# A change to a kernel

A Trainium2 kernel in Tile. Each change is traced through the code before it is run; then its result is given, and at the end why.

## The inputs

The reference program's inputs, by name, type and shape:

~~~text
L0_attn_hidden_states: float32 [16, 512, 128]
L0_attn_w_attn: float32 [384, 128]
L0_attn_b_attn: float32 [384]
L0_attn_w_proj: float32 [128, 128]
L0_attn_b_proj: float32 [128]
L0_ffn_Wg: float32 [128, 8]
L0_ffn_bg: float32 [8]
L0_ffn_W1: float32 [8, 128, 512]
L0_ffn_b1: float32 [8, 512]
L0_ffn_W2: float32 [8, 512, 128]
L0_ffn_b2: float32 [8, 128]
L1_attn_w_Q: float32 [128, 128]
L1_attn_w_K: float32 [128, 128]
L1_attn_w_V: float32 [128, 128]
L1_ffn_w_gate: float32 [352, 128]
L1_ffn_w_up: float32 [352, 128]
L1_ffn_w_down: float32 [128, 352]
~~~

## The kernel

This version passes the check below. Parts that the changes do not touch are left out, as marked.

~~~python
import math
from contextlib import ExitStack
import concourse.bass as bass
import concourse.tile as tile
from concourse import mybir
from concourse._compat import with_exitstack
F32 = mybir.dt.float32
BF16 = mybir.dt.bfloat16
I32 = mybir.dt.int32
F32R = mybir.dt.float32r
AF = mybir.ActivationFunctionType
ALU = mybir.AluOpType
AX = mybir.AxisListType
PSUM = bass.MemoryType.PSUM
P = 128
H = 16
D = 8
# ... lines 18 to 49 left out
):
    nc = tc.nc
    B, S, E = x_in.shape
    NC = S // P
    NE, _, DFF = w1.shape
    NF = DFF // P
    TS = 512
    CAP = B * S + TS
    NT = 2 * B * S // TS + NE - 1
    ROW = E + 3
    I = w_gate.shape[0]
    SCALE = float(D) ** -0.5
    cp = ctx.enter_context(tc.tile_pool(name="const", bufs=1))
    cst = cp.tile([P, C_END], F32, name="cst")
    nc.sync.dma_start(out=cst, in_=consts)
    ident = cst[:, C_ID : C_ID + P]
    xs = []
# ... lines 67 to 74 stand in the diff
    nc.scalar.dma_start(out=bqk_sb, in_=bqk)
    bv_sb = cp.tile([E, 1], F32, name="bv_sb")
    nc.scalar.dma_start(out=bv_sb, in_=bv.rearrange("o e -> e o"))
    wproj_sb = cp.tile([E, E], F32, name="wproj_sb")
    nc.scalar.dma_start(out=wproj_sb, in_=wproj)
    bproj_sb = cp.tile([1, E], F32, name="bproj_sb")
    nc.scalar.dma_start(out=bproj_sb, in_=bproj)
    wg_sb = cp.tile([E, NE], F32, name="wg_sb")
    nc.gpsimd.dma_start(out=wg_sb, in_=wg)
    bg_bc = cp.tile([P, 1, NE], F32, name="bg_bc")
    nc.gpsimd.dma_start(out=bg_bc[:, 0, :], in_=bg.partition_broadcast(P))
# ... lines 86 to 88 left out
    IC = 4
    IP = I // IC
# ... lines 91 to 97 left out
    nc.vector.tensor_copy(
        mask_bf, cst[:, C_MQ : C_MQ + P].unsqueeze(1).to_broadcast([P, 2, P])
# ... lines 100 to 109 left out
    slots = cp.tile([P, B, 2, NC], I32, name="slots")
# ... lines 111 to 115 left out
    rev = cst[:, C_REV : C_REV + NE].unsqueeze(1)
    first = cp.tile([P, NE], F32, name="first")
    nc.vector.tensor_scalar(
        first, cst[:, C_REV : C_REV + NE], -float(CAP), float(NE * CAP), ALU.mult, ALU.add
    )
    free = cp.tile([P, NE], F32, name="free")
    nc.vector.tensor_copy(free, first)
    last = {}
    def in_order(ins, queue="pe", passing=False):
        if queue in last:
            tc.add_manual_dep(
                ins.ins, last[queue].name,
                mybir.DependencyInfo(
                    mybir.DependencyClass.NoSync, mybir.DependencyReason.DATA
                ),
                reason="in_order",
            )
        if not passing:
            last[queue] = ins.ins
        return ins
    class Lane:
        def __init__(self, engine, queue):
            self.engine, self.queue = engine, queue
        def __getattr__(self, name):
            f = getattr(self.engine, name)
            def call(*args, **kw):
                ins = f(*args, **kw)
                return in_order(ins, self.queue) if self.queue in strict else ins
# ... lines 144 to 149 stand in the diff
        def stats():
            t = pool.tile([P, NC, 6], F32, tag="ln_st", name="ln_st")
            for c in range(NC):
                vec.bn_stats(t[:, c, :], xb[:, c, :])
            st["t"] = t
        def moments():
            mv = pool.tile([P, NC, 2], F32, tag="ln_mv", name="ln_mv")
            for c in range(NC):
                vec.bn_aggr(mv[:, c, :], st["t"][:, c, :])
            ve = pool.tile([P, NC], F32, tag="ln_ve", name="ln_ve")
# ... lines 160 to 166 stand in the diff
                nm, st["mv"][:, :, 0], -1.0, st["rstd"], ALU.mult, ALU.mult
            )
            st["nm"] = nm
        def apply(part):
            if part == 0:
                st["to"] = (
                    pool.tile([P, NC, E], F32, tag="xn", name="xn") if xn is None else xn()
                )
            to = st["to"]
            for c in range(NC // 2 * part, NC // 2 * (part + 1)):
                act.activation(
                    to[:, c, 0:E], xb[:, c, :], AF.Identity,
# ... lines 179 to 185 stand in the diff
        mv = pool.tile([P, NC, 2], F32, tag="ln_mv", name="ln_mv")
        for c in range(NC):
            ins = nc.vector.bn_stats(st[:, c, :], xb[:, c, :])
            if turns:
                in_order(ins, queue="dve")
        for c in range(NC):
            nc.vector.bn_aggr(mv[:, c, :], st[:, c, :])
        ve = pool.tile([P, NC], F32, tag="ln_ve", name="ln_ve")
        nc.vector.tensor_scalar(ve, mv[:, :, 1], EPS, None, ALU.add)
        rstd = pool.tile([P, NC], F32, tag="ln_rstd", name="ln_rstd")
        in_order(nc.gpsimd.tensor_tensor(rstd, ve, mhalf, ALU.pow), queue="pool")
        nm = pool.tile([P, NC], F32, tag="ln_nm", name="ln_nm")
        nc.vector.tensor_scalar(nm, mv[:, :, 0], -1.0, None, ALU.mult)
        if xn is None:
            xn = pool.tile([P, NC, E], F32, tag="xn", name="xn")
        if by_act:
            nc.vector.tensor_tensor(nm, nm, rstd, ALU.mult)
            for c in range(NC):
                nc.scalar.activation(
                    xn[:, c, 0:E], xb[:, c, :], AF.Identity,
                    bias=nm[:, c : c + 1], scale=rstd[:, c : c + 1],
                )
            return xn
        for c in range(NC):
            ins = (by or nc.gpsimd).tensor_scalar(
                xn[:, c, 0:E],
                xb[:, c, :],
                nm[:, c : c + 1],
                rstd[:, c : c + 1],
                ALU.add,
                ALU.mult,
            )
            if by is None:
                in_order(ins, queue="pool")
        return xn
    def mm(out, lhsT, rhs, start=True, stop=True):
        return in_order(nc.tensor.matmul(out, lhsT, rhs, start=start, stop=stop))
    def turn_to(out, src):
        return in_order(nc.tensor.transpose(out, src, ident))
    def transposed(pool, psum, src, tag, copy):
        ps = psum("ps_t")
        for c in range(NC):
            turn_to(ps[:, c * P : (c + 1) * P], src[:, c, 0:P])
        dst = pool.tile([P, S], F32, tag=tag, name=tag)
        copy(dst, ps)
        return dst
    def table(name, shape, dtype=F32):
        return cp.tile(shape, dtype, name=name)
    steps = table("steps", [P, 1, NT], I32)
    nc.gpsimd.iota(steps, pattern=[[0, 1], [1, NT]], base=0, channel_multiplier=0)
# ... lines 236 to 240 left out
    held = table("held", [P, NE, 1])
# ... lines 242 to 263 left out
    def plan_tiles(pool):
# ... lines 265 to 280 left out
        vec.tensor_tensor(
            past, stept.to_broadcast(wide), sofar.unsqueeze(1).to_broadcast(wide), ALU.is_ge
        )
        vec.tensor_reduce(kth, past, AX.X, ALU.add)
        vec.tensor_tensor(
            past, past, level.rearrange("p k o -> p o k").to_broadcast(wide), ALU.mult
        )
        vec.tensor_reduce(spot, past, AX.X, ALU.add)
        vec.tensor_tensor(spot, stept, spot, ALU.subtract)
        wide = [P, NT, NE]
        vec.tensor_tensor(
            has[:, 0], owned.rearrange("p e o -> p o e").to_broadcast(wide),
            kth.to_broadcast(wide), ALU.is_gt,
        )
        v = summed(has, NE, lambda u, i, j: has[:, u, :, i:j])
        vec.tensor_tensor(has[:, v], has[:, v], spot.to_broadcast(wide), ALU.is_le)
        vec.tensor_reduce(who, has[:, v], AX.X, ALU.add)
        vec.tensor_scalar(code, who[:, :, 0], -1.0, float(NE), ALU.mult, ALU.add)
        vec.tensor_tensor(
            has[:, 1 - v], rev.to_broadcast(wide), code.unsqueeze(2).to_broadcast(wide),
# ... lines 301 to 303 left out
        vec.tensor_tensor(
            mine, has[:, 1 - v], held.rearrange("p e o -> p o e").to_broadcast(wide), ALU.mult
        )
        vec.tensor_reduce(spot, mine, AX.X, ALU.add)
        vec.tensor_scalar(spot, spot, -float(TS), 0.0, ALU.add, ALU.max)
        vec.tensor_scalar(kth, kth, float(TS), None, ALU.mult)
        vec.tensor_tensor(row, kth[:, :, 0], spot[:, :, 0], ALU.min)
        vec.scalar_tensor_tensor(row, who[:, :, 0], float(CAP), row, ALU.mult, ALU.add)
        vec.tensor_copy(plan[:, 0, :], row[0:1, :])
        vec.tensor_scalar(who, who, float(NE - 1), None, ALU.min)
        vec.tensor_copy(plan[:, 1, :], who[0:1, :, 0])
    def clear(e):
        nc.sync.dma_start(
# ... lines 317 to 323 stand in the diff
            t = pool.tile([P, 2 * NC, n], dtype, tag=tag, name=tag, bufs=1)
            return t[:, 0:M, :]
        def bc(t):
            return t.to_broadcast([P, M, NE])
        revs = rev.to_broadcast([P, M, NE])
        def rows_tile(u):
            st[u] = pool.tile([P, NC, ROW], F32, tag="xg", name="xg", bufs=3)
# ... lines 331 to 356 stand in the diff
            eq = small("g_eq")
            vec.tensor_tensor(eq, p, bc(m), ALU.is_equal)
            vec.tensor_tensor(eq, eq, revs, ALU.mult)
            st["m", k], st["eq"] = m, eq
        def placed(k):
            r = small(f"g_r{k}", 1)
            vec.tensor_reduce(r, st["eq"], AX.X, ALU.max)
            oh = small(f"g_oh{k}")
            vec.tensor_tensor(oh, revs, bc(r), ALU.is_equal)
            st["r", k], st["o", k] = r, oh
        def first_of_two():
            marked(st["lg"], 1)
            placed(1)
        def second_of_two():
# ... lines 371 to 378 stand in the diff
            vec.tensor_tensor(d, st["m", 2], st["m", 1], ALU.subtract)
            act.activation(d, d, AF.Exp)
            st["both"], st["d"] = t, d
        def place():
            t = st["both"]
            ps = for_dve("ps_n")[:, 0, 0 : (M + 1) * NE]
            mm(ps[:, 0 : M * NE], tri[:, 0, :], t.rearrange("p m e -> p (m e)"), stop=False)
            p3 = ps.rearrange("p (m e) -> p m e", e=NE)
            for m in range(M):
                n = max(M - 1 - m, 1)
                mm(
                    p3[:, m + 1 : m + 1 + n, :], tri[:, 1 if m + 1 < M else 2, :],
                    t[:, m : m + 1, :].to_broadcast([P, n, NE]),
# ... lines 392 to 394 left out
        def taken():
            p3 = st["p3"]
            pos = small("g_eq")
            vec.tensor_tensor(pos, p3[:, 0:M, :], free.unsqueeze(1).to_broadcast([P, M, NE]), ALU.add)
            vec.tensor_tensor(free, pos[:, M - 1, :], p3[:, M, :], ALU.add)
            st["pos"] = pos
        def slot(k):
            o = st["o", k]
            vec.tensor_tensor(o, o, st["pos"], ALU.mult)
            r = small(f"g_at{k}", 1)
            vec.tensor_reduce(r, o, AX.X, ALU.add)
            vec.tensor_copy(
                slots[:, b0 : b0 + NG, k - 1, :], r.rearrange("p (u c) o -> p u (c o)", u=NG)
            )
        def shares():
            d = st["d"]
            w = small("g_w", 1)
            vec.tensor_scalar(w, d, 1.0, None, ALU.add)
            vec.reciprocal(w, w)
            vec.tensor_tensor(d, d, w, ALU.mult)
            st["w"] = w
        def fill(u):
            w, d = st["w"], st["d"]
            at = slice(u * NC, (u + 1) * NC)
            to = st[u]
            vec.tensor_tensor(to[:, :, E + 1 : E + 2], w[:, at], d[:, at], ALU.subtract)
            vec.tensor_copy(to[:, :, E + 2 : E + 3], d[:, at])
            vec.tensor_copy(to[:, :, E : E + 1], st["r", 1][:, at])
        def send(u, k, c):
            ins = in_order(nc.gpsimd.indirect_dma_start(
                out=x_rows[:, :],
                out_offset=bass.IndirectOffsetOnAxis(
                    ap=slots[:, b0 + u, k, c : c + 1], axis=0
                ),
                in_=st[u][:, c, :],
                in_offset=None,
            ), queue="pool", passing=True)
# ... lines 432 to 446 stand in the diff
        actx = ExitStack()
        front = actx.enter_context(tc.tile_pool(name=f"attn{layer}", bufs=2))
        pool = front
        keep = actx.enter_context(tc.tile_pool(name=f"keep{layer}", bufs=1))
        dram = actx.enter_context(
            tc.tile_pool(name=f"dram{layer}", bufs=2, space=bass.MemoryType.DRAM)
        )
        ps_s = actx.enter_context(tc.tile_pool(name=f"ps_s{layer}", bufs=2, space=PSUM))
        ring = {}
        def own_ring():
            ps_c = actx.enter_context(tc.tile_pool(name=f"ps_c{layer}", bufs=4, space=PSUM))
            ring["act"] = lambda name: ps_c.tile([P, S], F32, tag="c", name=name)
        if causal:
            own_ring()
        NP = 8
        NHF = 4
        NQK = 4
        def for_dve(name):
            return ps_s.tile([P, 2, S], F32, tag="s", name=name)
        def for_act(name):
            return ring["act"](name)
        wp = keep.tile([E, 2, E], F32, name="wp")
        def weights_turned():
            for t in range(2):
                vec.tensor_copy(
                    wp[:, t, :].rearrange("e (j d p) -> e j d p", j=2, d=D),
                    w_sb[:, t * E : (t + 1) * E].rearrange("e (j p d) -> e j d p", j=2, d=D),
                )
        if causal:
            bp = keep.tile([E, 2], F32, name="bp")
            for j in range(2):
                nc.sync.dma_start(
                    out=bp[64 * j : 64 * (j + 1), :],
                    in_=bqk[64 * j : 64 * (j + 1), :].rearrange("(p d) t -> d p t", d=D),
# ... lines 481 to 492 stand in the diff
            vec.tensor_scalar(pat, pat, -1.0, None, ALU.mult)
        zrow = dram.tile([4, 1, NC, P], F32, name="zrow", tag="zrow", bufs=1)
        nc.sync.dma_start(
            out=zrow[:, 0], in_=zeros[0:4, :, 0:P].to_broadcast([4, NC, P])
        )
        qs, ks, vas = [], [], []
        def strips(n):
            q = keep.tile([P, NHF, S], F32R, name=f"q{n}")
            in_order(nc.gpsimd.memset(q.bitcast(F32), 0.0), queue="pool")
            k = keep.tile([P, NHF, S], F32R, name=f"k{n}")
            vec.tensor_copy(
                k.rearrange("p n s -> p (n s)"), pat.to_broadcast([P, NHF * S])
            )
            qs.append(q)
            ks.append(k)
        def value_columns(n):
            va = keep.tile([P, NC, H, 32], F32, name=f"va{n}")
            in_order(nc.gpsimd.memset(va, 0.0), queue="pool")
            in_order(nc.gpsimd.memset(va[:, :, :, D : D + 1], 1.0), queue="pool")
# ... lines 512 to 517 stand in the diff
            def norm():
                st["xn"] = layernorm(front, b, turns=True)
            def turn():
                st["xnT"] = transposed(front, for_act, st["xn"], "xnT", act.copy)
            def split(t):
                if causal:
                    if t == 0:
                        st["ps"] = for_dve("ps_qk")
                    ps = st["ps"][:, t, :]
                else:
                    ps = for_act("ps_qk")
                mm(ps, wp[:, t, :], st["xnT"])
                hi = front.tile([P, S], F32R, tag="hi", name=f"hi{t}")
                lo = front.tile([P, S], F32R, tag="lo", name=f"lo{t}")
                st["split", t] = ps, hi, lo
                if causal:
                    return
                full = front.tile([P, S], F32, tag="full", name=f"full{t}", bufs=1)
                nc.scalar.copy(full, ps)
                nc.scalar.copy(hi, ps)
                in_order(
                    nc.gpsimd.tensor_tensor(lo, full, hi.bitcast(F32), ALU.subtract),
                    queue="pool",
# ... lines 541 to 545 left out
            def low(t):
                ps, hi, lo = st["split", t]
                vec.scalar_tensor_tensor(
                    lo, ps, bp[:, t : t + 1], hi.bitcast(F32), ALU.add, ALU.subtract
                )
                parted(t)
            def parted(t):
                parts = []
                for u, part in enumerate(st["split", t][1:]):
                    d = dram.tile([P, S], F32, tag=f"d{t}{u}", name=f"d{t}{u}")
                    nc.sync.dma_start(out=d, in_=part.bitcast(F32))
                    parts.append(d.rearrange("(a p) n -> a p n", p=NP))
                st[t] = parts
            def spread(hf):
                n = (2 * b + hf) % NQK
                cols = slice(NHF * hf, NHF * (hf + 1))
                for dst, parts, order in ((qs[n], st[0], (0, 0, 1, 1)), (ks[n], st[1], (0, 1, 0, 1))):
                    for c in range(4):
                        ins = nc.sync.dma_start(
                            out=dst[c::D].bitcast(F32), in_=parts[order[c]][:, cols, :]
                        )
                if b < 2 and causal:
                    in_order(ins, queue="sp")
                nc.sync.dma_start(out=qs[n][SM::SM_STEP].bitcast(F32), in_=zrow.rearrange("l o c p -> l o (c p)").to_broadcast([4, NHF, S]))
# ... lines 570 to 600 stand in the diff
            )
        def strip(j):
            return slice(64 * j, 64 * (j + 1))
        def row_max(b, g, c, pairs):
            hv = halves[b, g // 2]
            n = (c + 1) * P if causal else S
            ps = for_dve("ps_max")
            p0 = 2 * (g % 2) + pairs[0]
            m = len(pairs)
            for u in range(m):
                for j in range(2):
                    r = strip(j)
                    mm(
                        ps[:, j, u * n : (u + 1) * n],
                        hv["q"][r, p0 + u, c * P : (c + 1) * P], hv["k"][r, p0 + u, 0:n],
                        start=u == 0, stop=not causal,
                    )
            s4 = ps[:, :, 0 : m * n].rearrange("p j (u n) -> p j u n", u=m)
            if causal:
                for j in range(2):
                    mm(s4[:, j, :, n - P : n], ident_bf, mask_bf[:, 0:m, :], start=False)
            in_order(
                nc.vector.tensor_reduce(hv["mx"][:, c, :, p0 : p0 + m], s4, AX.X, ALU.max),
                queue="dve",
            )
        def part_max(b, hf):
            hv = halves[b, hf]
            ml = front.tile([P, NC, 2, 2, NHF], F32R, tag="ml", name="ml")
            vec.tensor_copy(ml[:, :, :, 0, :], hv["mx"])
            vec.tensor_tensor(
                ml[:, :, :, 1, :], hv["mx"], ml[:, :, :, 0, :].bitcast(F32), ALU.subtract
            )
            hv["ml"] = ml
        def put_max(b, hf):
            hv = halves[b, hf]
            ml = hv.pop("ml")
            ps = for_act("ps_mx")
            flat = ml.rearrange("p c j l n -> p c (j l n)").bitcast(F32)
            R = 4 * NHF
            for c in range(NC):
                turn_to(ps[0:R, c * P : (c + 1) * P], flat[:, c, :])
# ... lines 642 to 647 left out
        def main_parts(b, g):
            hv = halves[b, g // 2]
            va = state[b]["va"]
            pts = {}
            acc = {}
            def score(kc, pairs):
# ... lines 654 to 665 left out
                for j, ps in enumerate(tiles):
                    pt = pool.tile([P, S], F32, tag="pt", name="pt", bufs=12)
                    act.activation(pt[:, 0 : m * n], ps[:, 0 : m * n], AF.Exp, scale=SCALE)
                    if causal:
                        head = pt[:, 0 : m * n].rearrange("p (u n) -> p u n", u=m)[:, :, 0:P]
                        in_order(
# ... lines 672 to 675 left out
                            queue="pool",
# ... lines 677 to 679 left out
            def attend(kc):
                if kc == 0:
                    acc[0] = for_act("ps_av")
                av = acc[0]
                q0 = kc * P if causal else 0
                for i in range(2):
                    for j in range(2):
                        s = 2 * j + i
                        mm(
                            av[32 * s : 32 * (s + 1), q0:S],
                            va[:, kc, NP * j + 2 * g + i, :],
                            pts.pop((kc, i, j)),
                            start=kc == 0, stop=kc == NC - 1,
                        )
            def leave():
                t = pool.tile([P, S], F32, tag="av_sb", name="av_sb")
                act.copy(t, acc.pop(0))
                return t
            return score, attend, leave
        def divide(b, g, t):
            st = state[b]
            if g == 0:
                st["at"] = pool.tile([P, NC, E], F32, tag="at", name="at")
            ps = for_dve("ps_d")[:, 0, :]
            for c in range(NC):
                cols = slice(c * P, (c + 1) * P)
                turn_to(ps[:, cols], t[:, cols])
            p3 = ps.rearrange("p (n k) -> p n k", k=32)
            rec = pool.tile([P, NC * 4, 1], F32, tag="rec", name="rec")
            vec.reciprocal(rec, p3[:, :, D : D + 1])
            at = st["at"].rearrange("p c (j n d) -> p (c j) (n d)", j=2, d=D)
            vec.tensor_tensor(
                at[:, :, 2 * D * g : 2 * D * (g + 1)].rearrange("p m (i d) -> p m i d", d=D),
                p3[:, :, 0:D].rearrange("p (m i) d -> p m i d", i=2),
                rec.rearrange("p (m i) o -> p m i o", i=2).to_broadcast([P, NC * 2, 2, D]),
                ALU.mult,
            )
        def turn_back(b):
            if causal:
                state[b]["aT"] = transposed(pool, for_act, state[b]["at"], "aT", act.copy)
        def finish(b):
            at = state[b]["at"]
# ... lines 722 to 732 stand in the diff
                ), queue="pool")
            del state[b]
        LEAD = 3
        G = 4
        groups = [(b, g) for b in range(B) for g in range(G)]
        def parts(blocks):
            return [(0, 1)] if causal and 2 * blocks * P <= S else [(0,), (1,)]
        def max_steps(n):
# ... lines 741 to 747 left out
        def max_done(n, step=None):
            if n < len(groups) and n % 2 == 1:
                at = groups[n][0], (n % G) // 2
                if step is None:
                    part_max(*at)
                    put_max(*at)
                else:
                    soon.setdefault(step, []).append(lambda: part_max(*at))
                    later.setdefault(step, []).append(lambda: put_max(*at))
        soon, later, last_of = {}, {}, {}
        ahead = {}
        if causal:
            pro = {b: prologue(b) for b in range(3)}
# ... lines 761 to 789 stand in the diff
                for fs in max_steps(n):
                    for f in fs:
                        f()
                if n == 2:
                    value_columns(2)
                    run(2, "stats", "moments")
                max_done(n)
            for b in range(2, B):
                if b not in pro:
# ... lines 799 to 808 stand in the diff
        else:
            for b in range(2, B):
                later.setdefault(NC * (G * b - 6) - 8, []).append(lambda b=b: collect(front, b))
            hooks = {}
            def between(i, part, f):
                def run(misc):
                    ring["act"] = misc
                    f()
                hooks.setdefault((i, part), []).append(run)
            def start(b, i):
                norm, turn, q, k, first, values, second = prologue(b)
                between(i, 2, lambda: collect(front, b))
                between(i + 3, 0, norm)
                for m, f in enumerate((turn, q, k, first)):
                    between(i + 4 + m // 2, 2 * (m % 2), f)
                return values, second
            for b in range(B):
                between(2 + 2 * b, 0, lambda b=b: places_back(front, b))
            between(0, 2, weights_turned)
            between(0, 2, pattern)
            for n in range(3):
                between(1 + n, 2, lambda n=n: strips(n))
            between(4, 2, lambda: value_columns(0))
            values, second = start(0, NE - 1)
            between(NE + 5, 0, values)
            between(NE + 5, 2, second)
# ... lines 835 to 839 left out
            values, second = start(1, 2 * NE - 1)
            moe(hooks)
            pool = actx.enter_context(tc.tile_pool(name="scores", bufs=2))
            keep = actx.enter_context(tc.tile_pool(name="keep", bufs=1))
            own_ring()
            value_columns(1)
            strips(3)
            value_columns(2)
            ahead[1], ahead[2] = values, second
        behind, left = [], []
        gate = {}
        def gate_after(b, step):
# ... lines 852 to 884 stand in the diff
                    if b == B - 2:
# ... lines 886 to 892 stand in the diff
        for n, (b, g) in enumerate(groups):
            nxt = n + LEAD
            if not causal and nxt % G == 1 and nxt // G + 1 < B:
                *first, second = prologue(nxt // G + 1)
                for m, f in enumerate(first):
                    ahead[NC * n + m] = f
                ahead[NC * (n + 2)] = second
            steps = max_steps(nxt)
            score, attend, leave = main_parts(b, g)
            for kc in range(NC):
                now = NC * n + kc
                maxima = steps.pop(0) if steps else []
                scores = [lambda u=u: score(kc, u) for u in parts(NC - kc)]
                for f in soon.pop(now, []):
                    f()
                if maxima:
                    maxima.pop(0)()
                scores.pop(0)()
                if now in ahead:
                    ahead.pop(now)()
                if kc == 2 and left:
                    bb, gg, t = left.pop(0)
# ... lines 915 to 923 stand in the diff
                    f()
                for f in last_of.pop(now, []):
                    f()
                while behind:
                    behind.pop(0)()
                behind.append(lambda kc=kc, f=attend: f(kc))
            behind.append(lambda b=b, g=g, f=leave: left.append((b, g, f())))
            max_done(nxt, NC * (n + 1))
        while behind:
            behind.pop(0)()
        for bb, gg, t in left:
            divide(bb, gg, t)
            if gg == G - 1:
                turn_back(bb)
                finish(bb)
                if causal:
                    gate_after(bb, NC * len(groups))
        for step in sorted({*soon, *later, *last_of}):
            for when in (soon, later, last_of):
# ... lines 943 to 947 left out
    def quantized(pool, src, parts, n, dst, width=None, bufs=None):
# ... lines 949 to 959 left out
        nc.vector.tensor_reduce(mx, blocks(src), AX.X, ALU.max, apply_absolute_value=True)
        sc = small("q_sc")
        nc.vector.tensor_scalar(sc, mx, 1.0 / 6.0, 1e-12, ALU.mult, ALU.max)
# ... lines 963 to 979 left out
    def places_back(pool, b):
# ... lines 981 to 1022 left out
        at = pool.tile(few, F32, tag="pb_at", name="pb_at", bufs=1)
# ... lines 1024 to 1039 left out
    def moe(hooks):
# ... lines 1041 to 1047 left out
        tiles = {}
        def load(i):
            at = nc.sync.value_load(
# ... lines 1051 to 1108 left out
        def ffn_weights():
            parts_ = {}
            def lead(name, w):
                raw = pool.tile([IP, IC, E], F32, tag="raw_w", name="raw_w", bufs=1)
# ... lines 1113 to 1130 left out
            def trail():
                raw = pool.tile([E, I], F32, tag="raw_w", name="raw_d", bufs=1)
# ... lines 1133 to 1172 left out
    def gated_ffn():
        fctx = ExitStack()
        pool = fctx.enter_context(tc.tile_pool(name="ffn", bufs=2))
        ps_g = fctx.enter_context(tc.tile_pool(name="ps_gu", bufs=2, space=PSUM))
        ps_m = fctx.enter_context(tc.tile_pool(name="ps_mf", bufs=3, space=PSUM))
        ps_o = fctx.enter_context(tc.tile_pool(name="ps_of", bufs=1, space=PSUM))
        def misc(name):
            return ps_m.tile([P, S], F32, tag="m", name=name)
        st = {}
        def enter(b):
            xn = layernorm(pool, b, by_act=True)
# ... lines 1184 to 1190 left out
        def hidden(b):
            xqT = transposed(pool, misc, st[b], "xqT", nc.scalar.copy)
            h = pool.tile([P, NC, I], F32, tag="hid", name="hid", bufs=3)
            for c in range(NC):
                cols = slice(c * P, (c + 1) * P)
# ... lines 1196 to 1205 left out
        def leave(b):
# ... lines 1207 to 1214 left out
            for c in range(NC):
                cols = slice(c * P, (c + 1) * P)
# ... lines 1217 to 1221 left out
            xf = xs[b].rearrange("p c e -> p (c e)")
# ... lines 1223 to 1250 left out
def kernel(**inputs):
# ... lines 1252 to 1256 left out
    E = x.shape[-1]
# ... lines 1258 to 1282 left out
    for name, a in host.items():
        a = np.ascontiguousarray(a)
        arrays[f"in_{name}_dram"] = a
        args.append(
            nc.dram_tensor(
# ... lines 1288 to 1290 left out
    args.append(nc.dram_tensor("out_0_dram", x.shape, F32, kind="ExternalOutput").ap())
# ... lines 1292 to 1295 left out
~~~

## The check

Each version is built for the chip and then run in the instruction-level simulator with its race detector on. The run must end, and the outputs must be finite and agree with the reference within bounds. A version can fail by a data race, a semaphore race, a deadlock, NaN or inf, wrong values, a read of memory that it has not written, or a refusal by the build. The simulator fills memory that was never written with NaN and refuses most reads of bytes that still belong to an earlier tile. Tile gives a tile its slot at its first write; tiles of one tag take their slots in the order in which the code first writes them, while other ready work may be reordered; a deadlock over slots is found when the kernel is built.

## Change 1, to the kernel above

~~~diff
--- before.py
+++ after.py
@@ -67,8 +67,7 @@
     xs = [cp.tile([P, NC, E], F32, name=f"x{b}") for b in range(B)]
     def fetch(b):
         return nc.sync.dma_start(out=xs[b], in_=x_in[b].rearrange("(c p) e -> p c e", p=P))
-    for b in range(2):
-        fetch(b)
+    fetch(0)
     wqkv_sb = cp.tile([E, 3 * E], F32, name="wqkv_sb")
     nc.scalar.dma_start(out=wqkv_sb, in_=wqkv)
     bqk_sb = cp.tile([E, 2], F32, name="bqk_sb")
@@ -144,6 +143,7 @@
             return call
     strict = set()
     vec, act = Lane(nc.vector, "dve"), Lane(nc.scalar, "act")
+    gps = Lane(nc.gpsimd, "pool")
     def layernorm_steps(pool, b, xn=None):
         xb = xs[b]
         st = {}
@@ -160,7 +160,23 @@
             vec.tensor_scalar(ve, mv[:, :, 1], EPS, None, ALU.add)
             rstd = pool.tile([P, NC], F32, tag="ln_rstd", name="ln_rstd")
             in_order(nc.gpsimd.tensor_tensor(rstd, ve, mhalf, ALU.pow), queue="pool")
-            st["mv"], st["rstd"] = mv, rstd
+            st["mv"], st["rstd"], st["ve"] = mv, rstd, ve
+        def spread_of(tag):
+            std = pool.tile([P, NC], F32, tag=tag, name=tag)
+            in_order(nc.gpsimd.tensor_tensor(std, st["ve"], st["rstd"], ALU.mult), queue="pool")
+            st["std"] = std
+        def negate():
+            nm = pool.tile([P, NC], F32, tag="ln_nm", name="ln_nm")
+            vec.tensor_scalar(nm, st["mv"][:, :, 0], -1.0, None, ALU.mult)
+            st["nm"] = nm
+        def apply_all():
+            to = pool.tile([P, NC, E], F32, tag="xn", name="xn")
+            for c in range(NC):
+                in_order(nc.gpsimd.tensor_scalar(
+                    to[:, c, :], xb[:, c, :], st["nm"][:, c : c + 1], st["rstd"][:, c : c + 1],
+                    ALU.add, ALU.mult,
+                ), queue="pool")
+            st["to"] = to
         def shift():
             nm = pool.tile([P, NC], F32, tag="ln_nm", name="ln_nm")
             vec.scalar_tensor_tensor(
@@ -179,7 +195,10 @@
                     bias=st["nm"][:, c : c + 1], scale=st["rstd"][:, c : c + 1],
                 )
             return to
-        return stats, moments, shift, lambda: apply(0), lambda: apply(1)
+        return dict(
+            stats=stats, moments=moments, shift=shift, apply0=lambda: apply(0),
+            apply1=lambda: apply(1), spread_of=spread_of, negate=negate, apply_all=apply_all,
+        ), st
     def layernorm(pool, b, xn=None, by_act=False, by=None, turns=False):
         xb = xs[b]
         st = pool.tile([P, NC, 6], F32, tag="ln_st", name="ln_st")
@@ -317,7 +336,7 @@
             out=rows_of(x_rows, slice(e * CAP, e * CAP + TS)),
             in_=zeros.to_broadcast([P, TS // P, ROW]),
         )
-    def gate_steps(pool, for_act, for_dve, b0, NG):
+    def gate_steps(pool, for_dve, b0, NG, bias_gate):
         M = NG * NC
         st = {}
         def small(tag, n=NE, dtype=F32):
@@ -331,26 +350,13 @@
             return st[u]
         def norm(u):
             return layernorm_steps(pool, b0 + u, lambda: rows_tile(u))
-        def turned(u):
-            st["xnT"] = transposed(pool, for_act, st[u], "xnT", act.copy)
-        def logits(u, part):
-            xnT = st["xnT"]
-            if u == 0 and part == 0:
+        def logits(u, lane, rstd, raw):
+            if u == 0:
                 st["lg"] = small("g_lg")
-            if part == 0:
-                st["ps"] = for_dve("ps_g")[:, 0, 0 : NC * NE]
-            for c in range(NC // 2 * part, NC // 2 * (part + 1)):
-                mm(
-                    st["ps"][:, c * NE : (c + 1) * NE], xnT[:, c * P : (c + 1) * P], wg_sb,
-                    start=c == 0, stop=c == NC - 1,
-                )
-        def logits_out(u):
-            vec.tensor_tensor(
-                st["lg"][:, u * NC : (u + 1) * NC, :],
-                st.pop("ps").rearrange("p (c e) -> p c e", e=NE),
-                bg_bc.to_broadcast([P, NC, NE]),
-                ALU.add,
-            )
+            lg = st["lg"][:, u * NC : (u + 1) * NC, :]
+            lane.tensor_tensor(lg, raw, bias_gate.to_broadcast([P, NC, NE]), ALU.add)
+            lane.tensor_tensor(lg, lg, rstd.unsqueeze(2).to_broadcast([P, NC, NE]), ALU.mult)
+            lane.tensor_tensor(lg, lg, bg_bc.to_broadcast([P, NC, NE]), ALU.add)
         def marked(p, k):
             m = small(f"g_m{k}", 1)
             vec.tensor_reduce(m, p, AX.X, ALU.max)
@@ -371,8 +377,9 @@
             lg = st["lg"]
             vec.scalar_tensor_tensor(lg, st["o", 1], MASKED, lg, ALU.mult, ALU.add)
             marked(lg, 2)
+        def second_placed():
+            placed(2)
         def both():
-            placed(2)
             t = small("g_both", dtype=BF16)
             vec.tensor_tensor(t, st["o", 1], st["o", 2], ALU.add)
             d = small("g_d", 1)
@@ -432,15 +439,15 @@
             tc.declare_no_dep(ins.ins, group="sent", reason="other rows")
             tc.add_to_no_dep_group("sent", ins.ins)
         return dict(
-            norm=norm, turned=turned, logits=logits, logits_out=logits_out, send=send,
-            first_of_two=first_of_two, second_of_two=second_of_two, both=both, place=place,
+            norm=norm, logits=logits, send=send, first_of_two=first_of_two,
+            second_of_two=second_of_two, second_placed=second_placed, both=both, place=place,
             taken=taken, slot=slot, shares=shares, fill=fill,
         )
     SM, SM_STEP = 4, 32
     def attention(layer):
         causal = layer == 0
         if causal:
-            strict.update(("dve", "act"))
+            strict.update(("dve", "act", "pool"))
         else:
             strict.clear()
         w_sb = wqkv_sb if causal else w1q_sb
@@ -481,12 +488,37 @@
                 )
             bv_bc = keep.tile([E, P], F32, name="bv_bc")
             b_bc = keep.tile([P, 1, E], F32, name="b_bc")
-            def bias_rows():
+            EG = E + NE
+            wv = keep.tile([E, EG], F32, name="wv")
+            wo = keep.tile([E, EG], F32, name="wo")
+            bias_gate = keep.tile([P, 1, NE], F32, name="bias_gate")
+            def turned_square(src, name):
+                ps = for_dve("ps_w")[:, 0, 0:P]
+                turn_to(ps, src)
+                t = front.tile([P, S], F32, tag="av_sb", name=name)[:, 0:P]
+                vec.tensor_copy(t, ps)
+                return t
+            def gate_weights():
+                mean = front.tile([P, S], F32, tag="av_sb", name="mean")[:, 0:P]
+                vec.memset(mean, 1.0 / E)
+                ps = for_dve("ps_w")[:, 0, 0:NE]
+                mm(ps, mean, wg_sb)
+                vec.tensor_tensor(wv[:, E:EG], wg_sb, ps, ALU.subtract)
+                vec.tensor_copy(wv[:, 0:E], w_sb[:, 2 * E : 3 * E])
+            def projection_weights():
                 vec.tensor_copy(bv_bc, bv_sb.to_broadcast([E, P]))
                 ps = for_dve("ps_b")[:, 0, 0:P]
                 mm(ps, bv_bc, wproj_sb, stop=False)
                 mm(ps, ones, bproj_sb, start=False)
                 vec.tensor_copy(b_bc[:, 0, :], ps)
+                vec.tensor_copy(wo[:, 0:E], wproj_sb)
+                for lhs, to in (
+                    (turned_square(wproj_sb, "wprojT"), wo[:, E:EG]),
+                    (turned_square(b_bc[:, 0, :], "b_T"), bias_gate[:, 0, :]),
+                ):
+                    ps = for_dve("ps_w")[:, 0, 0:NE]
+                    mm(ps, lhs, wv[:, E:EG])
+                    vec.tensor_copy(to, ps)
         pat = keep.tile([P, 1], F32, name="pat")
         def pattern():
             vec.tensor_reduce(pat, ident[:, SM::SM_STEP], AX.X, ALU.add)
@@ -512,6 +544,7 @@
             vas.append(va)
         NV = 3
         state = {}
+        raws = {}
         halves = {}
         def prologue(b):
             st = {}
@@ -570,31 +603,59 @@
                 mx = front.tile([P, NC, 2, NHF], F32, tag="mx", name="mx", bufs=3)
                 halves[b, hf] = dict(q=qs[n], k=ks[n], mx=mx)
             def values():
-                ps = for_act("ps_v")
+                va = vas[b % NV]
+                state[b] = dict(va=va)
+                if not causal:
+                    ps = for_act("ps_v")
+                    for c in range(NC):
+                        cols = slice(c * P, (c + 1) * P)
+                        mm(ps[:, cols], st["xnT"][:, cols], w_sb[:, 2 * E : 3 * E])
+                    act.copy(
+                        va.rearrange("p c h d -> p (c h) d")[:, :, 0:D],
+                        ps.rearrange("p (n d) -> p n d", d=D),
+                    )
+                    return
+                ps = for_dve("ps_v")
                 for c in range(NC):
-                    cols = slice(c * P, (c + 1) * P)
-                    mm(ps[:, cols], st["xnT"][:, cols], w_sb[:, 2 * E : 3 * E])
-                va = vas[b % NV]
-                act.copy(
-                    va.rearrange("p c h d -> p (c h) d")[:, :, 0:D],
-                    ps.rearrange("p (n d) -> p n d", d=D),
+                    mm(ps[:, c // 2, EG * (c % 2) : EG * (c % 2 + 1)],
+                       st["xnT"][:, c * P : (c + 1) * P], wv)
+                p4 = ps[:, :, 0 : 2 * EG].rearrange("p b (c e) -> p b c e", e=EG)
+                for u in range(2):
+                    act.copy(
+                        va[:, 2 * u : 2 * u + 2, :, 0:D],
+                        p4[:, u, :, 0:E].rearrange("p c (h d) -> p c h d", d=D),
+                    )
+                raw = front.tile([P, NC, NE], F32, tag="raw", name="raw", bufs=4)
+                vec.tensor_tensor(
+                    raw.rearrange("p (b c) e -> p b c e", b=2), p4[:, :, :, E:EG],
+                    ln["std"].rearrange("p (b c o) -> p b c o", b=2, o=1)
+                    .to_broadcast([P, 2, NC // 2, NE]),
+                    ALU.mult,
                 )
-                state[b] = dict(va=va)
+                state[b]["raw"] = raw
             if causal:
-                stats, moments, shift, apply0, apply1 = layernorm_steps(front, b)
-                def applied():
-                    st["xn"] = apply1()
+                steps, ln = layernorm_steps(front, b)
+                def moments():
+                    steps["moments"]()
+                    steps["spread_of"]("ln_sd")
+                    steps["negate"]()
+                def turn_it():
+                    st["xn"] = ln["to"]
+                    turn()
                 def biased():
                     in_order(nc.gpsimd.tensor_tensor(
                         xs[b], xs[b], b_bc.to_broadcast([P, NC, E]), ALU.add
                     ), queue="pool")
+                def first_moments():
+                    steps["moments"]()
+                    steps["shift"]()
                 return dict(
-                    stats=stats, moments=moments, shift=shift, apply0=apply0, apply1=applied,
-                    turn=turn, biased=biased,
+                    stats=steps["stats"], moments=moments, apply=steps["apply_all"],
+                    first_moments=first_moments, apply0=steps["apply0"], apply1=steps["apply1"],
+                    spread=lambda: steps["spread_of"]("ln_sd"), turn=turn_it, biased=biased,
                     both=lambda: (split(0), split(1), high(0), high(1)),
                     low=lambda: (low(0), low(1)),
-                    first=lambda: spread(0), values=values,
-                    second=lambda: spread(1),
+                    first=lambda: spread(0), values=values, second=lambda: spread(1),
                 )
             return norm, turn, lambda: split(0), lambda: split(1), lambda: spread(0), values, (
                 lambda: spread(1)
@@ -722,11 +783,17 @@
             xf = xs[b].rearrange("p c e -> p (c e)")
             if causal:
                 aT = state[b]["aT"]
-                ps = for_dve("ps_o")[:, 0, :]
+                ps = for_dve("ps_o")
                 for c in range(NC):
-                    cols = slice(c * P, (c + 1) * P)
-                    mm(ps[:, cols], aT[:, cols], wproj_sb)
-                vec.tensor_tensor(xf, xf, ps, ALU.add)
+                    mm(ps[:, c // 2, EG * (c % 2) : EG * (c % 2 + 1)],
+                       aT[:, c * P : (c + 1) * P], wo)
+                p4 = ps[:, :, 0 : 2 * EG].rearrange("p b (c e) -> p b c e", e=EG)
+                x4 = xs[b].rearrange("p (b c) e -> p b c e", b=2)
+                vec.tensor_tensor(x4, x4, p4[:, :, :, 0:E], ALU.add)
+                raw = state[b]["raw"]
+                raws[b] = raw
+                r4 = raw.rearrange("p (b c) e -> p b c e", b=2)
+                vec.tensor_tensor(r4, r4, p4[:, :, :, E:EG], ALU.add)
             else:
                 in_order(nc.gpsimd.tensor_tensor(
                     xf, xf, at.rearrange("p c e -> p (c e)"), ALU.add
@@ -761,29 +828,33 @@
             def run(b, *names):
                 for name in names:
                     pro[b][name]()
-            run(0, "stats", "moments")
+            run(0, "stats", "first_moments")
+            fetch(1)
             weights_turned()
-            run(0, "shift", "apply0", "apply1", "turn", "both")
+            run(0, "apply0", "apply1", "turn", "both")
             pattern()
             strips(0)
-            run(1, "stats", "moments")
+            run(1, "stats", "first_moments")
             run(0, "low", "first")
-            bias_rows()
-            run(1, "shift", "apply0", "apply1", "turn", "both")
+            strips(1)
+            run(1, "apply0", "apply1", "turn", "both")
             value_columns(0)
-            strips(1)
-            run(0, "values", "second")
+            gate_weights()
+            run(0, "spread", "values", "second")
             run(1, "low")
-            run(0, "biased")
             strips(2)
             run(1, "first")
             value_columns(1)
-            run(1, "values", "biased")
+            run(1, "spread", "values")
             strips(3)
             run(1, "second")
+            projection_weights()
+            run(0, "biased")
+            run(1, "biased")
             in_order(fetch(2), queue="sp")
             for b in range(3, B):
-                later.setdefault(NC * G * (b - 2) - 14, []).append(lambda b=b: fetch(b))
+                at = max(NC * G * (b - 2) - 20, 0)
+                later.setdefault(at, []).append(lambda b=b: fetch(b))
             for e in range(NE + 1):
                 later.setdefault(6 + 2 * e, []).append(lambda e=e: clear(e))
             for n in range(LEAD):
@@ -799,10 +870,10 @@
                     pro[b] = prologue(b)
                 T = NC * G * (b - 2)
                 for name, at, when in (
-                    ("stats", -5, last_of), ("moments", -1, last_of), ("shift", 1, later),
-                    ("apply0", 1, last_of), ("apply1", 2, last_of), ("biased", 4, later),
-                    ("turn", 5, later), ("both", 7, later), ("low", 7, last_of),
-                    ("first", 9, later), ("values", 10, later), ("second", 16, later),
+                    ("stats", -13, later), ("moments", -9, later), ("apply", 2, later),
+                    ("biased", 3, later), ("turn", 6, later), ("values", 7, later),
+                    ("both", 10, last_of), ("low", 11, soon), ("first", 13, later),
+                    ("second", 16, later),
                 ):
                     if T + at >= 0:
                         when.setdefault(T + at, []).append(pro[b][name])
@@ -852,33 +923,35 @@
             ng = 2 if b < B - 2 else 1
             u = b % ng
             if u == 0:
-                gate[0] = gate_steps(pool, for_act, for_dve, b, ng)
+                gate[0] = gate_steps(pool, for_dve, b, ng, bias_gate)
             f = gate[0]
-            stats, moments, shift, apply0, apply1 = f["norm"](u)
+            norm, ln = f["norm"](u)
+            lane = gps if ng == 2 else vec
             if ng == 2:
                 steps = (
-                    (1, 2), (2, 2), (4, 1), (4, 2), (5, 2), (7, 1), (8, 2), (9, 2), (10, 0),
-                    (10, 1), (11, 1), (12, 1), (13, 1), (14, 0), (14, 1), (15, 1), (15, 1),
+                    (1, 1), (2, 1), (3, 1), (4, 1), (9, 1), (10, 1), (9, 1), (10, 1), (11, 1),
+                    (12, 1), (13, 1), (14, 0), (16, 1), (18, 1), (20, 1), (21, 1), (21, 1),
                 )
             else:
                 steps = (
-                    (1, 2), (2, 1), (3, 1), (3, 2), (3, 2), (5, 1), (6, 1), (6, 2), (7, 0),
-                    (7, 1), (8, 1), (8, 1), (9, 1), (10, 0), (10, 1), (10, 2), (10, 2),
+                    (1, 1), (1, 1), (3, 1), (3, 1), (3, 2), (4, 2), (6, 1), (7, 1), (8, 1),
+                    (8, 1), (9, 1), (10, 0), (9, 1), (10, 1), (10, 2), (9, 1),
                 )
             todo = [
-                stats, moments, shift, apply0, apply1, lambda: f["turned"](u),
-                lambda: f["logits"](u, 0), lambda: f["logits"](u, 1), lambda: f["logits_out"](u),
+                norm["stats"], norm["moments"],
+                lambda: f["logits"](u, lane, ln["rstd"], raws.pop(b)),
+                norm["shift"], norm["apply0"], norm["apply1"],
             ]
             if u == ng - 1:
                 todo += [
-                    f["first_of_two"], f["second_of_two"], f["both"], f["place"], f["taken"],
-                    lambda: f["slot"](1), lambda: f["slot"](2), f["shares"],
+                    f["first_of_two"], f["second_of_two"], f["second_placed"], f["both"],
+                    f["place"], f["taken"], f["shares"], lambda: f["slot"](1),
+                    lambda: f["slot"](2),
                 ]
+                todo += [lambda v=v: f["fill"](v) for v in range(ng)]
             todo = list(zip(steps, todo))
             if u == ng - 1:
-                d = steps[-1][0]
-                for v in range(ng):
-                    todo.append(((d + 3 * v, 2), lambda v=v: f["fill"](v)))
+                d = max(steps)[0]
                 rows = [(v, k, c) for v in range(ng) for k in range(2) for c in range(NC)]
                 for m, r in enumerate(rows):
                     at = d + 1 + m
@@ -886,7 +959,7 @@
                         at = NC * len(groups) - step + (3 if m >= len(rows) // 2 else 0)
                     todo.append(((at, 1), lambda r=r: f["send"](*r)))
                 if b == B - 1:
-                    todo.append(((d + 1, 2), lambda: plan_tiles(pool)))
+                    todo.append(((d, 2), lambda: plan_tiles(pool)))
             whens = soon, later, last_of
             for (d, w), run in todo:
                 whens[w].setdefault(step + d, []).append(run)
@@ -915,9 +988,10 @@
                     divide(bb, gg, t)
                     if gg == G - 1:
                         later.setdefault(now + 1, []).append(lambda bb=bb: turn_back(bb))
-                        later.setdefault(now + 2, []).append(lambda bb=bb: finish(bb))
+                        at = now + (3 if causal else 2)
+                        later.setdefault(at, []).append(lambda bb=bb: finish(bb))
                         if causal:
-                            gate_after(bb, now + 2)
+                            gate_after(bb, at)
                 for f in later.pop(now, []):
                     f()
                 for f in maxima + scores:
~~~

### Trace

1. Hunks in order.
- Prologue loads: only `fetch(0)` stays ahead of the weights; `fetch(1)` moves later.
- `gps` Lane on queue "pool".
- `layernorm_steps`: adds `spread_of` (tag ln_sd), `negate` (ln_nm), `apply_all` (xn, GpSimd); returns a dict and `st`.
- `gate_steps`: transposes and matmuls dropped; `logits` is three elementwise ops on `raw`, `bias_gate`, `rstd`, `bg_bc`. `second_placed` is split from `both`.
- New keep tiles `wv`, `wo` [128, E+NE] and `bias_gate`; `gate_weights` and `projection_weights` use ps_s and front tag av_sb.
- `values` (causal): a two-bank tile, `raw` (tag raw, bufs=4). `finish`: two banks, updates xs and raw.
- Prologue order, fetch offsets, step tables, gate offsets; finish at now+3.

2. Algebra. Is the folded logit the same number? `mm(ps, mean, wg_sb)` with every entry 1/E gives the column mean, so `wv[:, E:EG]` is the centred gate weight G. Columns of G sum to 0, hence LN(y)@wg = rstd*(y@G). `values` yields xn@G = rstd1*(x@G); multiplying by std = ve*rstd1 restores x@G. In `projection_weights` the lhsT is wproj transposed, so the product is wproj@G; with b_bc transposed it is b@G in every row. `finish` adds a@wproj@G, `logits` adds `bias_gate`, multiplies by the second rstd, then adds `bg_bc`. `biased` changes xs and not raw, and the bias enters the logits only once. The forms agree up to fp32 rounding.

3. PSUM. With S=512, NC=4, `for_dve` gives [P,2,512] fp32, two banks. Output c goes to bank c//2, columns EG*(c%2) on; 2*EG is 2*(128+NE), so NE up to 128 fits 512. Does the second start in a bank damage the first? The Trainium skill's PSUM page says the first-matmul flag clears bits over the bank and not data. Each product is one complete matmul, so nothing accumulates afterwards. The b_bc pair stays open in its own tile with start=False second.

4. Readers of ps_v: two ACT copies and one DVE product share the tile's banks. The dependence tracker serialises same-bank accesses of two engines within a tensor, so these are ordered. The DVE product has one PSUM input, `p4`, and an SBUF `ln["std"]`; `finish` pairs PSUM with xs or raw. All writes go to fp32 SBUF. The views have at most three free dimensions, as in `divide`. GpSimd operands in `logits`, `apply_all` and `spread_of` are all SBUF.

5. First reads. b=0: stats, first_moments (writes mv, ve, rstd, nm), then apply0/apply1; `turn_it` reads `ln["to"]`, set by part 0. `spread` runs before `values`, so std exists. `fetch(1)` stands before `run(1, "stats", ...)`. value_columns(0) and gate_weights precede values(0). strips(1) precedes second(0), strips(2) first(1), strips(3) second(1). b=2 runs "moments" at n==2, which now includes std and nm; its apply comes at step 2. For b=3, fetch is at max(-4,0)=0 and stats at 3; for b=4, fetch at 12 and stats at 19. In each case the load is first. `wo` and `bias_gate` are written before the loop, ahead of finish(0).

6. av_sb, two slots: mean, wprojT, b_T. The third takes mean's slot, whose last reader is a matmul in gate_weights. Both turned squares are alive together, exactly two. Then `leave` follows after their matmuls. No cycle there.

7. Layernorm tags with two slots, shared by prologues and gates. Does a third tile arrive while two are held? Batch b occupies steps 16b..16b+15; divide of its last group is at 16b+18, finish at 16b+21. Gate 0: stats 22, moments 23, logits 24, shift 25, applies 30 and 31. Prologue 3: moments 7, apply 18. Prologue 4: moments 23, apply 34. ln_rstd: prologue 3 free after 18; prologue 4 and gate 0 take two at 23, free after 34 and 31; prologue 5 and gate 1 take them at 39. ln_nm follows the same times. ln_st: 19/22, both read by 23, next at 35. The counts hold.

8. ln_sd: prologue 2 read at 7, prologue 3 written at 7 and read at 23, prologue 4 written at 23 and read at 39. Two live at once is the maximum.

9. raw, bufs=4: raw 0 and 1 in the prologue, 2 at step 7, 3 at 23, 4 at 39. raw 0 is last read by gate logits at 24, so 39 finds a free slot. In general, allocation b+4 is at 16b+39 against release at 16b+24. `raws[b]` is set by finish at `step`, popped at step+3: no KeyError.

10. Gate tables. Two-batch: 6+9+2=17 actions and 17 pairs. Single: 6+9+1=16 and 16. For u=0 of a pair the zip stops at six. Order for the pair: second_of_two 10, second_placed 11, both 12, place 13, taken soon 14, shares 16, slots 18 and 20, fills 21, sends from 22. Single: place 9, shares and fill 9, taken soon 10, slot 1 later 10, slot 2 last_of 10, sends after. The fill needs w, d and r only, and shares is appended ahead of it. `max(steps)[0]` gives 21 and 10. plan_tiles follows taken at 10.

11. Single-buffer small tags at the pair-to-single boundary, the tightest place. The pair ending at B-3 has step 16(B-2)+5; slot 2 is at 16(B-1)+9, fill at 16(B-1)+10. Gate B-2 begins first_of_two at 16(B-1)+11, when g_eq and g_r1 are first rewritten. Both last readers come earlier. g_lg is rewritten at +8, last read long before. xg (three slots): B-4's last ordinary send is 16B+2; B-1's apply0 is 16B+3. The printed branch for `b == B - 2` only places sends at the tail.

12. ps_s has two slots. ps_qk spans last_of T+10 to soon T+11; only attends, on ps_c, come between. ps_n spans place to soon next step. Could a second ps_max need its slot while the in-order PE queue waits? The diff's old table had place at (13,1) and taken at (14,0), unchanged for pairs; for the single batch it was (7,1) and (8,1), now (9,1) and (10,0), which is shorter. A held slot leaves the other free for ps_max, whose reduce follows directly.

13. q/k strips: first(b) at T+13 rewrites strips of b-2's first half, used to T+7; row_max needs them at T+20. second at T+16 follows use up to T+15 and precedes need at T+28. va of b-3 is last attended by about T, values at T+7. xn is read by turn at T+6. The in-place bias at T+3 comes after apply at T+2, and the tile dependence orders it.

14. SBUF growth is about 1 KiB for wv and wo plus small tiles; the total cannot be formed from the printed lines.

15. Weighing. No first read without a writer, no slot cycle and no illegal operand was found. What remains is near-tied routing changed by new rounding, and hidden space limits. The riskiest new access is `raws.pop(b)` with its four-slot ring; the gate's offset (3, 1), giving release at 16b+24 before 16b+39, closes it. The forecast is that the check passes.

Verdict before the run: it passes the check (chance of passing: 80 in 100).

### Result

The version passed the check. It also gave the right result on a Trainium2 chip.

## Why change 1 passed

A near version deadlocked:

~~~text
DeadlockException: Deadlock detected!
Tile g_r1_11447 (needed by I-11448, InstTensorReduce from kernel.py::141) is waiting for a slot of tag 'g_r1' (without tag= or offset=, a tile's tag is its name) of pool 'attn0' (bufs=1); all of that tag's slots are held by g_r1_11058.
If the tiles on a line above must be live at the same time, raise bufs= for their tag or give some of them another tag.
  line 1366, in kernel: with tile.TileContext(nc) as tc:
~~~

From that version to this one:

~~~diff
--- before.py
+++ after.py
@@ -935,6 +935,6 @@
             else:
                 steps = (
-                    (1, 1), (1, 1), (3, 1), (3, 1), (3, 2), (4, 2), (4, 1), (5, 1), (6, 1),
-                    (6, 1), (7, 1), (8, 0), (7, 1), (8, 1), (8, 2), (7, 1),
+                    (1, 1), (1, 1), (3, 1), (3, 1), (3, 2), (4, 2), (6, 1), (7, 1), (8, 1),
+                    (8, 1), (9, 1), (10, 0), (9, 1), (10, 1), (10, 2), (9, 1),
                 )
             todo = [
~~~

The tightest place is the handover of the `bufs=1` gate tags from the last pair to the first single gate. With NC = 4 and G = 4, the pair ending at B-3 has base step 16(B-2)+5. Its `fill`, at (21, 1), runs at 16(B-1)+10 and still reads `st["r", 1][:, at]`, the tile of tag g_r1.

The single gate for B-2 has base step 16(B-1)+5. Its entry (6, 1) puts `first_of_two` at 16(B-1)+11, one step after that last read. `placed(1)` then takes the g_r1 slot.

The near version had (4, 1) there, so `placed(1)` ran at 16(B-1)+9, one step before the `fill`. In layer 0 `strict` holds "dve", so each `vec` instruction is ordered behind the one before. The new `vec.tensor_reduce(r, st["eq"], AX.X, ALU.max)` waits for the slot, while the `fill` that would release it stands behind that reduce. The message fits: an `InstTensorReduce` waits for g_r1 of 'attn0', held by an older g_r1. It does not print the holder's reader; in the printed code only the `fill` reads that tile after `placed(1)`. g_eq would not block: its last read, slot 2 at 16(B-1)+9, was queued first in the same list.

The rule comes from the code (single buffer, forced order) and the message.

The trace in hindsight. The forecast was right. Step 11 decided it: 16(B-1)+10 for the fill against 16(B-1)+11 for `first_of_two` recounts correctly, and the near version's deadlock is this case reversed.

Step 12 is false: "for the single batch it was (7,1) and (8,1) ... which is shorter". In the removed single table place is (9, 1) and taken (10, 0), the same as now.

Step 7 is false for one tag: "ln_nm follows the same times". The gate writes ln_nm in `shift`, at 25, not at 23; the slots still suffice.

Step 15 ranks `raws.pop(b)` riskiest; the g_r1 margin is one step, that of raw fifteen.

The pass settles the doubts on space and rounding. Step 14's total rested on left-out lines.

To carry over. When step tables move work between gates that share `bufs=1` tags on a forced in-order queue, compute for each tag the old gate's last read and the new gate's first write. Do this above all where a pair gate hands over to a single gate with a shorter table.
